# A change to a kernel

A Trainium2 kernel in raw Bass. Each change is traced through the code before it is run; then its result is given, and at the end why.

## The inputs

From the reference program:

~~~python
kernel_name = 'mk_xattn_ffn_d1_seqx_r4_665f51'
~~~

The reference program's inputs, by name, type and shape:

~~~text
x: float32 [16, 256, 256]
ctx_1024: float32 [16, 256, 256]
L0_xattn_Wq: float32 [256, 256]
L0_xattn_bq: float32 [256]
L0_xattn_Wk: float32 [256, 256]
L0_xattn_bk: float32 [256]
L0_xattn_Wv: float32 [256, 256]
L0_xattn_bv: float32 [256]
L0_ffn_Wg: float32 [256, 8]
L0_ffn_W1: float32 [8, 256, 1024]
L0_ffn_b1: float32 [8, 1024]
L0_ffn_W2: float32 [8, 1024, 256]
L0_ffn_b2: float32 [8, 256]
~~~

## The kernel

This version passes the check below. Parts that the changes do not touch are left out, as marked.

~~~python
import math
from contextlib import ExitStack
import numpy as np
import concourse.bass as bass
from concourse import mybir
F32 = mybir.dt.float32
F16 = mybir.dt.float16
BF16 = mybir.dt.bfloat16
I32 = mybir.dt.int32
ALU = mybir.AluOpType
ACT = mybir.ActivationFunctionType
AX = mybir.AxisListType
P = 128
def build(nc, x_d, ctx_d, wq_d, bq_d, wk_d, bk_d, wv_d, bv_d, wg_d, w1_d, b1_d, w2_d, b2_d, out_d):
    B, S, D = x_d.shape
    E, _, FF = w1_d.shape
    N = B * S
    K = max(N * 2 // E, 1)
# ... lines 19 to 24 left out
    KT = K // P
# ... lines 26 to 44 left out
    SLOW = 7
    BASE_UP = [sum(1.5 * x for x in STEP[:r]) for r in range(SLOW + 1)]
    HOTS = 4
# ... lines 48 to 52 left out
    with ExitStack() as stack:
        def sb(name, shape, dt=F32):
            return stack.enter_context(nc.sbuf_tensor(name, shape, dt))
# ... lines 56 to 58 left out
        ident = sb("ident", [P, P])
        before16 = sb("before16", [P, P], BF16)
        same16 = sb("same16", [P, P], BF16)
# ... lines 62 to 65 left out
        iota16 = sb("iota16", [P, P], F16)
        iota8 = sb("iota8", [P, KT], F16)
        rowno = sb("rowno", [P, NT, KT], F16)
        mhalf = sb("mhalf", [P, 2, TP])
        eps = sb("eps", [P, TP])
        act_tick = sb("act_tick", [P, 1]); dve_tick = sb("dve_tick", [P, 4]); pool_tick = sb("pool_tick", [P, KT + 1])
        w_hi = sb("w_hi", [P, DC, D], F16)
        w_lo = sb("w_lo", [P, DC, D], F16)
        wg = sb("wg", [P, DC, E])
        wgc = sb("wgc", [P, DC, E])
        wg16 = sb("wg16", [P, DC, 2 * E], F16)
# ... lines 77 to 81 left out
        m_w = [sb(f"m_w{i}", [P, DC, D], F16) for i in "hl"]
# ... lines 83 to 90 left out
        xrow = sb("xrow", [P, TP, 2, D], F16)
# ... lines 92 to 94 left out
        xT = [sb(f"xT{i}", [P, DC, PAIR], F16) for i in "hl"]
        cT = [sb(f"cT{i}", [P, DC, PAIR], F16) for i in "hl"]
        gT = [sb(f"gT{i}", [P, DC, PAIR], F16) for i in "hl"]
        v = [sb(f"v{i}", [P, 2, TP, D], F16) for i in "hl"]
        prob = sb("prob", [P, TP, S])
        pT = [sb(f"pT{i}", [P, SC, PAIR], F16) for i in "hl"]
# ... lines 101 to 111 left out
        c128 = sb("c128", [P, 1], BF16)
# ... lines 113 to 115 left out
        slow_at = sb("slow_at", [P, SLOW + 1, 3])
        slow_base = sb("slow_base", [P, SLOW + 1])
        slow_thr = sb("slow_thr", [P, 3])
        slow_sign = sb("slow_sign", [P, 3])
        slow_sum = sb("slow_sum", [P, SLOW])
# ... lines 121 to 147 left out
        lo_e = sb("lo_e", [P, NT, 2], F16)
        hi_e = sb("hi_e", [P, NT, 2], F16)
        oneh = sb("oneh", [P, NT, P], F16)
        inhi = sb("inhi", [P, NT, KT], F16)
        val = sb("val", [P, NT, KT], F16)
# ... lines 153 to 157 left out
        ex16 = ex[:].bitcast(F16)
        exT = sb("exT", [P, 2 * DC, K], F16)
        w1r = sb("w1r", [P, DC, FF]); w2r = sb("w2r", [P, FC, D])
        w1 = [sb(f"w1{i}", [P, DC, FF], F16) for i in "hl"]
        w2 = [sb(f"w2{i}", [P, FC, D], F16) for i in "hl"]
        b1e = sb("b1e", [P, FC])
        b2e = sb("b2e", [P, D])
        g32 = sb("g32", [P, 2, PAIR])
        hid = [xres[:, i * NT // 2:(i + 1) * NT // 2, :].bitcast(F16).rearrange("p t d -> p (t d)")
               .rearrange("p (f k) -> p f k", f=FC) for i in range(2)]
        yt = sb("yt", [P, 2, D])
        yo = sb("yo", [P, KT, D])
        b2g = sb("b2g", [P, D]); gfs = sb("gfs", [P, 1])
        w_raw = ex[:].rearrange("p t d -> p (t d)")[:, 0:3 * DC * D].rearrange("p (w c d) -> p w c d", w=3, c=DC)
        prep = [yo[:].rearrange("p t d -> p (t d)")[:, i * DC * D:(i + 1) * DC * D] for i in range(3)]
# ... lines 173 to 185 stand in the diff
            ln1_st var_s rstd_s ln1_nmr xn_rdy xbv wg_hi_s wg_lo_s
            x_tr x_hi x_lo c_tr c_hi c_lo g_mm g_hi g_lo v_mm v_hi v_lo
            s_mm s_max s_nb s_exp s_ri p_tr p_hi p_lo o_mm o_ev
            ln2_st late_st late_rstd ln2_nmr xn2_pool xn2_rdy row_hi row_lo row_t st_x1 st_xn st_x6
            x2_tr x2_ev l_mm l_ev
# ... lines 191 to 199 stand in the diff
            for n in range(NP + 2):
                body(n, n)
        def runs(n, k, shift):
            return 0 <= k - shift < NP
        LD_X, LD_C = (s["ld_x0"], s["ld_x1"]), (s["ld_c0"], s["ld_c1"])
        def landed(n):
            return 16 * (n // 2 + 1)
        def half(a, h):
# ... lines 208 to 213 left out
        def _(sp):
# ... lines 215 to 218 left out
            for i, w_d in enumerate((wq_d, wk_d)):
                sp.dma_start(w_raw[:, i], w_d.rearrange("(c p) e -> p c e", p=P)).then_inc(s["ld_wqk"], 16)
            sp.dma_start(ctx[:, 0, 0:2], cv[:, 0:2, :]).then_inc(s["ld_half"], 16)
            sp.dma_start(ctx[:, 0, 2:TP], cv[:, 2:TP, :]).then_inc(LD_C[0], 16)
            for i in range(2):
                if i:
                    sp.wait_ge(LD_C[0], landed(0))
                    sp.dma_start(ctx[:, 1], cv[:, TP:2 * TP, :]).then_inc(LD_C[1], 16)
                sp.dma_start(xres[:, i * TP:(i + 1) * TP, :], xv[:, i * TP:(i + 1) * TP, :]).then_inc(LD_X[i], 16)
            sp.dma_start(bv_bc[:], bv_d.partition_broadcast(P)).then_inc(s["ld_bv"], 16)
            def store_x1(i):
                part = slice(i * NT // ST_X1, (i + 1) * NT // ST_X1)
                sp.wait_ge(s["o_ev"], (i + 1) * NT // ST_X1)
                sp.dma_start(ov[:, part, :], xres[:, part, :]).then_inc(s["st_x1"], 16)
            def body(n, k):
                if n + 2 < NP:
                    sp.wait_ge(s["c_tr"], n + 2)
                    sp.dma_start(ctx[:, n % 2], cv[:, tiles(n + 2), :]).then_inc(LD_C[n % 2], 16)
                    sp.wait_ge(s["ln1_st"], 2 * (n + 1))
                    sp.dma_start(xres[:, tiles(n + 2), :], xv[:, tiles(n + 2), :]).then_inc(LD_X[n % 2], 16)
                if k == 1:
                    sp.dma_start(w2r[:, :, :], w2_d[0].rearrange("(c p) d -> p c d", p=P)).then_inc(s["ld_w2"], 16)
                if k == 3:
                    sp.dma_start(w1r[:, :, :], w1_d[0].rearrange("(c p) f -> p c f", p=P)).then_inc(s["ld_w1"], 16)
                if n == NP - 2:
                    for e in range(E):
                        sp.dma_start(b2_bc[:, e, :], b2_d[e, :].partition_broadcast(P)).then_inc(s["ld_b2"], 16)
# ... lines 246 to 248 left out
                if n == NP + 1:
                    sp.wait_ge(s["gate_r"], 2)
                    sp.dma_start(rv[:, :, D:D + E], gate[:, :, :]).then_inc(s["st_gate"], 16)
                if runs(n, k, 2):
                    sp.wait_ge(s["row_lo"], TP * (n - 1))
                    if n - 2 < LAST:
                        if n >= 3:
                            sp.wait_ge(s["l_mm"], n - 2)
                        for t in range(TP):
                            sp.dma_start_transpose(x2T[:, :, t * P:(t + 1) * P], xrow[:, t].rearrange("p a d -> p (a d)")).then_inc(s["row_t"], 16)
                    rows = xrow6 if n - 2 == LAST else xrow[:]
                    sp.dma_start(rv[:, tiles(n - 2), 0:D], rows.rearrange("p t a d -> p t (a d)").bitcast(F32)
                                 ).then_inc(s["st_x6" if n - 2 == LAST else "st_xn"], 16)
                if NP - 2 <= n < NP:
                    store_x1(n - (NP - 2))
            phase_a(body)
# ... lines 265 to 270 stand in the diff
                        sp.wait_ge(s["h_mm"], 2 * FC * (e - 1) + FC * (h + 1))
                    for t in range(h * KT // 2, (h + 1) * KT // 2):
                        sp.dma_start_transpose(exT[:, :, t * P:(t + 1) * P], ex16[:, t, 0:2 * D]).then_inc(s[ext], 16)
            def next_w1(e):
                sp.wait_ge(s["w1_lo_s"], 4 * e)
                sp.dma_start(w1r[:, :, :], w1_d[e].rearrange("(c p) f -> p c f", p=P)).then_inc(s["ld_w1"], 16)
            rows_T(0, True)
            next_w1(1)
            for e in range(1, E):
                sp.wait_ge(s["w2_lo_s"], 4 * e)
                sp.dma_start(w2r[:, :, :], w2_d[e].rearrange("(c p) f -> p c f", p=P)).then_inc(s["ld_w2"], 16)
# ... lines 282 to 284 left out
            sp.wait_ge(s["sc_done"], 16 * KT * E)
            sp.wait_ge(s["st_x1"], 16 * ST_X1)
            sp.wait_ge(s["st_xn"], 16 * (NP - 1))
            sp.wait_ge(s["st_x6"], 16)
            sp.wait_ge(s["st_gate"], 16)
        @block.gpsimd
        def _(pool):
            pool.memset(ident[:], 0.0).then_inc(s["const0"], 1)
# ... lines 293 to 295 left out
            pool.affine_select(out=ident[:], in_=ident[:], compare_op=ALU.not_equal, fill=1.0, base=0,
# ... lines 297 to 302 left out
            pool.memset(eps[:], EPS).then_inc(s["const1"], 1)
# ... lines 304 to 313 left out
            def scales(i, first, second):
# ... lines 315 to 318 left out
                if second:
                    pool.wait_ge(s["ln2_st"], 2 * (i - 2))
                which = slice(0 if first else 1, 2 if second else 1)
                pool.tensor_scalar(rstd12[:, which].rearrange("p w (a b) -> p (w a) b", a=2),
                                   st12[:, which].rearrange("p w a k -> p (w a) k")[:, :, 2:6:3],
                                   1.0 / (D * XS * XS), EPS / (XS * XS), ALU.mult, ALU.add).then_inc(s["var_s"], 1)
# ... lines 325 to 327 left out
                if first:
                    pool.tensor_tensor(pairs_of(nmr1), st1[:, :, 1:6:3], rstd1.rearrange("p (a b) -> p a b", a=2), ALU.mult).then_inc(s["ln1_nmr"], 1)
                    pool.wait_ge(s["ln1_nmr"], 2 * i + 1)
                    pool.tensor_scalar(nmr1[:], nmr1[:], -1.0, XS, ALU.mult, ALU.add).then_inc(s["ln1_nmr"], 1)
            def late_rstd(m):
                i = m - LAST
                pool.wait_ge(s["late_st"], 2 * (i + 1))
                pool.tensor_scalar(pairs_of(rstd2L[:, i]), st2L[:, i, :, 2:6:3], 1.0 / (D * XS * XS), EPS / (XS * XS), ALU.mult, ALU.add).then_inc(s["late_rstd"], 1)
                pool.wait_ge(s["late_rstd"], 2 * i + 1)
                pool.tensor_tensor(rstd2L[:, i], rstd2L[:, i], mhalf[:, 0], ALU.pow).then_inc(s["late_rstd"], 1)
            def add_bv(n):
                pool.wait_ge(s["xn_rdy"], TP * (n + 1))
                pool.tensor_tensor(xres[:, tiles(n), :], xres[:, tiles(n), :], bv_bc[:].unsqueeze(1).broadcast_to([P, TP, D]), ALU.add).then_inc(s["xbv"], 1)
# ... lines 341 to 357 left out
                    pool.tensor_scalar(xn2[:, m % 2, t], xres[:, m * TP + t], st2[:, t // 2, 1 + 3 * (t % 2):2 + 3 * (t % 2)], rstd2[:, t:t + 1],
                                       ALU.subtract, ALU.mult).then_inc(s["xn2_pool"], 1)
                pool.wait_ge(s["xn2_pool"], TP * (m + 1))
                split_rows(m)
            pool.wait_ge(s["const1"], 5)
            scales(0, True, False)
            pool.iota(iota16[:], [[1, P]], base=0, channel_multiplier=0,
                      allow_small_or_imprecise_dtypes=True).then_inc(s["const3"], 1)
# ... lines 366 to 372 stand in the diff
            pool.memset(reset[:, :, 0:1], 0.0)
            pool.memset(reset[:, :, 1:NT], 1.0)
            pool.memset(cnt7[:, :, 7:8], float(N))
            pool.wait_ge(s["const3"], 2)
            for r in range(R1):
                pool.memset(gain7[:, :, r + r // HI1, 0:7], STEP1[r])
                pool.tensor_scalar(apart7[:, r], digits[:], STEP1[r], 0.0, ALU.mult, ALU.add)
            pool.memset(gain7[:, :, 0:HI1 + 2:HI1 + 1, 7:8], 0.0)
            for r in range(SLOW):
                for c in range(3):
                    pool.memset(slow_at[:, r, c:c + 1], BASE_UP[r] + (c + 1) * STEP[r] - 0.5)
            pool.memset(slow_at[:, SLOW], BASE_UP[SLOW])
            pool.memset(slow_base[:, 0:1], 0.0)
            pool.memset(most[:], float(N - 2 * K + 1))
            for r in range(SLOW, ROUNDS):
# ... lines 388 to 391 left out
            pool.memset(c128[:], 128.0).then_inc(s["const3"], 1)
# ... lines 393 to 400 left out
                    late_rstd(LAST)
                    split_rows(LAST, 0, TP - 1)
                if n == NP + 1:
                    late_rstd(LAST + 1)
                    split_rows(LAST, TP - 1, TP)
                    split_rows(LAST + 1)
            phase_a(body)
            rows_out = out_d.rearrange("b s d -> (b s) d")
# ... lines 409 to 422 stand in the diff
                    pool.indirect_dma_start(out=ex[:, t, :], out_offset=None, in_=rows_d,
                                            in_offset=bass.IndirectOffsetOnAxis(ap=ids[:, t:t + 1], axis=0)
                                            ).then_inc(s["gat_b" if t >= KT // 2 else f"gat_{t}" if first else "gat_a"], 16)
            def scatter(e, first, last=False):
                if not first:
                    pool.wait_ge(s["sc_done"], 16 * KT * e)
                for t in range(KT):
                    if last and t == KT - 1:
                        pool.wait_ge(s["y_last"], 1)
                    else:
                        pool.wait_ge(s["y_o"], KT * e + t + 1)
                    if not (first or last):
                        pool.wait_ge(s["tick_s"], KT * (e - 1) + t + 1)
                    if not last:
                        pool.tensor_tensor(pool_tick[:, t + 1:t + 2], eps[:, 0:1], eps[:, 0:1], ALU.add).then_inc(s["tick_s"], 1)
                    pool.indirect_dma_start(out=rows_out, out_offset=bass.IndirectOffsetOnAxis(ap=ids_s[:, t:t + 1], axis=0),
                                            in_=yo[:, t, :], in_offset=None, compute_op=ALU.add).then_inc(s["sc_done"], 16)
# ... lines 440 to 445 stand in the diff
            scatter(0, True)
            with pool.Fori(1, E - 1) as e:
                gather(e + 1, False)
                scatter(e, False)
            scatter(E - 1, False, True)
        @block.scalar
        def _(act):
            def hi(dst, src, mm, done, count, scale=1.0, bias=0.0, func=ACT.Identity):
# ... lines 454 to 468 left out
            def x1_evict(m):
                for h in range(2):
                    act.wait_ge(s["x2_tr"], 2 * (m - LAST) + h + 1)
                    act.activation(half(x1T[m - LAST], h), by_half(C_, h), ACT.Copy).then_inc(s["x2_ev"], 1)
            def evict_v(n):
                if n < NP - 1:
                    act.wait_ge(s["v_mm"], n + 1)
                    act.activation(v[0][:, n % 2], D_[:].rearrange("p a (b d) -> p (a b) d", d=D), ACT.Identity).then_inc(s["v_hi"], 1)
                else:
                    for h in range(2):
                        act.wait_ge(s["v_mm"], n + 1 + h)
                        act.activation(v[0][:, n % 2, 2 * h:2 * h + 2], D_[:, h, :].rearrange("p (b d) -> p b d", d=D), ACT.Identity).then_inc(s["v_hi"], 1)
            def w1_hi(e, c):
                act.activation(w1[0][:, c], w1r[:, c], ACT.Copy, scale=FS).then_inc(s["w1_hi_s"], 1)
# ... lines 483 to 488 left out
            act.activation(bcol[:], A_[:, 1, 0:NB1 + 2 * DC], ACT.Copy).then_inc(s["b_col"], 1)
            hi(wkT[0].rearrange("p c d -> p (c d)"), B_[:, 1, :], "wqk_tr", "wk_hi", 2, scale=AS)
            hi(wqcT[0], wqc, "wqc_s", "wqc_hi", DC)
            hi(half(cT[0], 0), by_half(C_, 0), "c_tr", "c_hi", 1, scale=XS)
            hi(w_hi[:], w_raw[:, 2], "ld_wv", "w_hi_s", 16, scale=AS)
            hi(half(cT[0], 1), by_half(C_, 1), "c_tr", "c_hi", 2, scale=XS)
# ... lines 495 to 497 left out
            def body(n, k):
                if n == NP - 1:
                    hi(xT[0][:], C_[:], "x_tr", "x_hi", n + 1)
# ... lines 501 to 506 left out
                if k == 0:
                    act.wait_ge(s["ld_wg"], 16)
                    act.activation(wg16[:, :, 0:E], wg[:], ACT.Copy, scale=AS).then_inc(s["wg_hi_s"], 1)
# ... lines 510 to 515 left out
                if runs(n, k, -1):
                    hi(xT[0][:], C_[:], "x_tr", "x_hi", n + 1)
# ... lines 518 to 525 left out
                if k >= NP:
                    x1_evict(n - 2)
                    if n == NP:
                        act.activation(act_tick[:], eps[:, 0:1], ACT.Sigmoid)
                        apply_ln2(LAST)
                if runs(n, k, 0):
# ... lines 532 to 534 left out
                    for h in range(2):
# ... lines 536 to 538 left out
                        for t in range(2 * h, 2 * h + 2):
                            act.activation(prob[:, t, :], D_[:, t // 2, (t % 2) * S:(t % 2 + 1) * S], ACT.Exp,
# ... lines 541 to 550 left out
            act.activation(khi[:], kint[:, 0].rearrange("p (a b) -> p a b", a=2), ACT.Copy).then_inc(s["khi_s"], 1)
            act.wait_ge(s["khi_s"], 1)
            act.wait_ge(s["const3"], 3)
            def slow_sum_up(r):
                act.wait_ge(s["slow_mm"], r)
                act.activation(slow_sign[:], B_[:, 1, 0:3], ACT.Sign, bias=most[:], scale=-1.0,
                               accum_out=slow_sum[:, r - 1:r]).then_inc(s["slow_s"], 1)
                act.wait_ge(s["slow_s"], 3 * r - 1)
                act.activation(slow_base[:, r:r + 1], slow_sum[:, r - 1:r], ACT.Identity, bias=slow_base[:, r - 1:r],
                               scale=0.5 * STEP[r - 1]).then_inc(s["slow_s"], 1)
                act.wait_ge(s["slow_s"], 3 * r)
            for r in range(SLOW):
                if r:
                    slow_sum_up(r)
                act.activation(slow_thr[:], slow_at[:, r], ACT.Identity, bias=slow_base[:, r:r + 1]).then_inc(s["slow_s"], 1)
                act.wait_ge(s["slow_s"], 3 * r + 1)
# ... lines 567 to 570 left out
                if r == 2:
                    act.wait_ge(s["kint_s"], 2)
                    act.activation(klo[:], kint[:, 1].rearrange("p (a b) -> p a b", a=2), ACT.Copy,
                                   scale=1.0 / (1 << LO_BITS)).then_inc(s["klo_s"], 1)
            slow_sum_up(SLOW)
            act.activation(gain[:, SLOW, 3:4], slow_at[:, SLOW, 0:1], ACT.Identity, bias=slow_base[:, SLOW:SLOW + 1]).then_inc(s["slow_s"], 1)
            act.activation(act_tick[:], eps[:, 0:1], ACT.Gelu)
            def layer1(e, first):
                act.wait_ge(s["b1e_s"], e + 1)
                for u in range(2 * FC):
                    h, f = u // FC, u % FC
                    act.wait_ge(s["h_mm"], 2 * FC * e + u + 1)
                    src = bank[(u % 4) // 2][:, u % 2, :]
                    if not (first and u < 2):
                        act.wait_ge(s["h_lo"], 2 * FC * e + u - 1)
                    act.activation(g32[:, u % 2, :], src, ACT.Gelu, bias=b1e[:, f:f + 1],
                                   scale=1.0 / (XS * FS))
                    if not first and f == 0:
                        act.wait_ge(s["y_mm"], KT * (e - 1) + (KT // 2) * (h + 1))
                    act.activation(hid[0][:, f, h * 512:(h + 1) * 512], src, ACT.Gelu, bias=b1e[:, f:f + 1],
                                   scale=1.0 / (XS * FS)).then_inc(s["h_hi"], 1)
            def layer2(e, first, last):
                act.wait_ge(s["ge_s"], e + 1)
                if not first:
                    act.wait_ge(s["sc_done"], 16 * KT * e)
                if not last:
                    act.wait_ge(s["ld_w1"], 16 * (e + 2))
                if last:
                    act.wait_ge(s["b2e_s"], e + 1)
                    act.activation(b2g[:], b2e[:], ACT.Copy, scale=ge[:, KT - 1:KT]).then_inc(s["b2g_s"], 1)
                for t in range(KT - 1 if last else KT):
                    if not last and t < DC:
# ... lines 603 to 611 stand in the diff
            with act.Fori(1, E - 1) as e:
                layer1(e, False)
                layer2(e, False, False)
            layer1(E - 1, False)
            layer2(E - 1, False, True)
        @block.vector
        def _(dve):
            def stats(n, st, a, h):
# ... lines 620 to 631 left out
            def search_constants():
# ... lines 633 to 635 left out
                dve.tensor_scalar(same16[:], apart[:], 0.0, None, ALU.is_equal).then_inc(s["same_s"], 1)
                dve.wait_ge(s["same_s"], 1)
                dve.wait_ge(s["const1"], 6)
                dve.tensor_tensor(order16[:, 0], same16[:], before16[:], ALU.mult).then_inc(s["early_s"], 1)
                dve.tensor_copy(order16[:, 1:4], same16[:, :].unsqueeze(1).broadcast_to([P, 3, P])).then_inc(s["early_s"], 1)
# ... lines 641 to 658 left out
            dve.tensor_reduce(wq_sum[:], B_[:, 0, :].rearrange("p (c d) -> p c d", c=DC), AX.X, ALU.add).then_inc(s["wq_off_s"], 1)
# ... lines 660 to 662 left out
            dve.scalar_tensor_tensor(wq_off[:], wq_sum[:], -1.0 / D, bq256[:], ALU.mult, ALU.add).then_inc(s["wq_off_s"], 1)
            dve.wait_ge(s["wq_off_s"], 3)
            for c in range(DC):
                dve.tensor_scalar(wqc[:, c, :], B_[:, 0, c * D:(c + 1) * D], wq_off[:, c:c + 1], AS, ALU.add, ALU.mult).then_inc(s["wqc_s"], 1)
# ... lines 667 to 669 left out
            lo(half(cT[1], 0), by_half(C_, 0), half(cT[0], 0), "c_hi", 1, "c_lo", XS)
            lo(w_lo[:], w_raw[:, 2], w_hi[:], "w_hi_s", 1, "w_lo_s", AS)
            lo(half(cT[1], 1), by_half(C_, 1), half(cT[0], 1), "c_hi", 2, "c_lo", XS)
# ... lines 673 to 680 left out
            def body(n, k):
# ... lines 682 to 686 left out
                def low_v():
                    if n < NP - 1:
                        lo(v[1][:, n % 2], D_[:].rearrange("p a (b d) -> p (a b) d", d=D), v[0][:, n % 2], "v_hi", n + 1, "v_lo")
                    else:
                        for h in range(2):
                            lo(v[1][:, n % 2, 2 * h:2 * h + 2], D_[:, h, :].rearrange("p (b d) -> p b d", d=D),
# ... lines 693 to 709 left out
                def late_logit(m):
                    i = m - LAST
                    src = (D_[:, 1, 0:TP * E], B_[:, 0, 0:TP * E])[i]
# ... lines 713 to 715 left out
                def add_attended(t):
# ... lines 717 to 719 left out
                    dve.scalar_tensor_tensor(xt, A_[:, t // 2, (t % 2) * D:(t % 2 + 1) * D], rinv[:, t:t + 1], xt,
                                             ALU.mult, ALU.add).then_inc(s["o_ev"], 1)
                def row_max():
                    for h in range(2):
# ... lines 724 to 726 left out
                        dve.tensor_reduce(nmax[:, 2 * h:2 * h + 2], D_[:, h, :].rearrange("p (b k) -> p b k", k=S), AX.X, ALU.max, negate=True).then_inc(s["s_max"], 1)
# ... lines 728 to 732 left out
                if n == NP - 1:
                    lo(xT[1][:], C_[:], xT[0][:], "x_hi", n + 1, "x_lo")
                if runs(n, k, 0):
                    for c in range(DC):
                        dve.wait_ge(s["g_hi"], DC * n + c + 1)
                        dve.scalar_tensor_tensor(gT[1][:, c, :], A_[:, c, :], ub[:, c:c + 1], gT[0][:, c, :],
                                                 ALU.add, ALU.subtract).then_inc(s["g_lo"], 1)
# ... lines 740 to 747 left out
                if runs(n, k, -1):
                    lo(xT[1][:], C_[:], xT[0][:], "x_hi", n + 1, "x_lo")
# ... lines 750 to 775 left out
                if 0 <= n - 3 < LAST:
                    src = D_ if n == NP else C_
                    dve.wait_ge(s["l_mm"], NP - 1 if n == NP else n - 2)
                    dve.tensor_reduce(logit[:, tiles(n - 3), :], src[:, 0, 0:2 * TP * E].rearrange("p (t a e) -> p t e a", a=2, e=E),
                                      AX.X, ALU.add).then_inc(s["l_ev"], 1)
                if n == NP - 1:
                    dve.wait_ge(s["u_mm"], 2)
                    dve.scalar_tensor_tensor(wgc[:], C_[:, 1, 0:E].unsqueeze(1).broadcast_to([P, DC, E]), -1.0 / D, wg[:],
                                             ALU.mult, ALU.add).then_inc(s["wgc_s"], 1)
# ... lines 785 to 804 left out
            def digit(e, r):
# ... lines 806 to 808 left out
                dve.tensor_reduce(cnt7[:, e, 0:7], folded[:, 0:7 * NT // FOLD].rearrange("p (j t) -> p j t", j=7), AX.X, ALU.add).then_inc(THR[e], 1)
# ... lines 810 to 813 left out
            def relative(e):
                dve.wait_ge(s["k01_s"], 4)
                dve.scalar_tensor_tensor(krel01[:, e], khi01[:, e], gain7[:, e, HI1, 7:8], klo01[:, e], ALU.subtract, ALU.add).then_inc(s["k01_s"], 1)
                dve.wait_ge(s["k01_s"], 5 + 4 * e)
            def selected(e):
# ... lines 819 to 822 left out
                dve.tensor_tensor_scan(upto01[:, e].rearrange("p a t -> p (a t)"), reset[:].rearrange("p a t -> p (a t)"),
                                       above01[:, e].rearrange("p a t -> p (a t)"), 0.0, ALU.mult, ALU.add).then_inc(s["k01_s"], 1)
# ... lines 825 to 861 left out
            def digit_all(r):
                b = r + r // HI_ROUNDS
                dve.wait_ge(s["srch_mm"], r - SLOW + 1)
                dve.scalar_tensor_tensor(passed[:], D_[:, 1, 0:4], float(K), gain[:, b, :], ALU.is_ge, ALU.mult,
                                         accum_out=gain[:, b + 1, 3:4]).then_inc(s["thr_s"], 1)
                dve.wait_ge(s["thr_s"], r - SLOW + 1)
                if r == HI_ROUNDS - 1:
                    dve.wait_ge(s["klo_s"], 1)
                    dve.scalar_tensor_tensor(krel[:], khi[:], gain[:, HI_ROUNDS, 3:4], klo[:], ALU.subtract, ALU.add).then_inc(s["krel_s"], 1)
# ... lines 871 to 874 left out
            def behind_unit(u):
                i, step = divmod(u - 1, 3)
                if u == 1:
                    dve.wait_ge(s["slow_s"], 3 * SLOW + 1)
                if step == 0:
                    if i:
                        digit_all(SLOW + i - 1)
                    compare_all(SLOW + i, 0)
                    compare_all(SLOW + i, 1)
                elif step == 1:
                    compare_all(SLOW + i, 2)
            def threshold():
# ... lines 887 to 892 left out
                for a, op in enumerate((ALU.is_gt, ALU.is_equal)):
                    for h in range(2):
                        dve.tensor_scalar(junk[:, 2 * a + h, 0], keyT[:, h], kth, None, op, ALU.add,
                                          accum_out=tot[:, a, h:h + 1]).then_inc(s["tot_s"], 1)
                dve.wait_ge(s["kq_mm"], 1)
                kb = D_[:, 0, 0:E].unsqueeze(1).broadcast_to([P, NT, E])
# ... lines 899 to 912 left out
            def split_places(c, e0, e1):
                if e1 <= FIRST:
                    marked = above01[:, e0]
                    dve.wait_ge(s["off_mm"], c)
                    dve.scalar_tensor_tensor(place01[:, e0], C_[:, e0, 0:2 * NT].rearrange("p (a t) -> p a t", a=2), NOWHERE, marked,
                                             ALU.subtract, ALU.mult).then_inc(s["pos_a"], 1)
                    dve.wait_ge(s["pos_a"], c)
                    dve.scalar_tensor_tensor(pos[:, :, e0:e1].rearrange("p t o -> p (t o)"), place01[:, e0, 0], NOWHERE, place01[:, e0, 1],
                                             ALU.add, ALU.add).then_inc(s["pos_s"], 1)
                else:
                    dve.wait_ge(s["pref_mm"], 1)
                    dve.scalar_tensor_tensor(place[:, :, :, e0:e1].rearrange("p a t e -> p (a t) e"),
                                             D_[:, 1, :].rearrange("p (x e) -> p x e", e=E)[:, :, e0:e1], NOWHERE,
# ... lines 926 to 928 left out
                    dve.scalar_tensor_tensor(pos[:, :, e0:e1], place[:, 0, :, e0:e1], NOWHERE, place[:, 1, :, e0:e1],
                                             ALU.add, ALU.add).then_inc(s["pos_s"], 1)
# ... lines 931 to 936 left out
            def places(e, first):
                if not first:
                    dve.wait_ge(s["id_mm"], e)
                dve.tensor_copy(lo_e[:], loi[:, :, bass.ds(e, 1)].broadcast_to([P, NT, 2])).then_inc(s["lo_s"], 1)
                dve.tensor_copy(hi_e[:], hii[:, :, bass.ds(e, 1)].broadcast_to([P, NT, 2])).then_inc(s["hi_s"], 1)
                dve.wait_ge(s["hi_s"], 2 * e + 1)
                dve.tensor_tensor(inhi[:].rearrange("p t (k o) -> p t k o", o=2),
                                  iota8[:].rearrange("p (k o) -> p k o", o=2).unsqueeze(1).broadcast_to([P, NT, KT // 2, 2]),
                                  hi_e[:].unsqueeze(2).broadcast_to([P, NT, KT // 2, 2]), ALU.is_equal).then_inc(s["hi_s"], 1)
                dve.wait_ge(s["hi_s"], 2 * e + 2)
                dve.tensor_tensor(val[:], inhi[:], rowno[:], ALU.mult).then_inc(s["val_s"], 1)
                dve.wait_ge(s["lo_s"], e + 1)
            def onehot(j):
                part = slice(NT // HOTS * j, NT // HOTS * (j + 1))
                dve.tensor_tensor(oneh[:, part].rearrange("p t (k o) -> p t k o", o=2),
                                  iota16[:].rearrange("p (k o) -> p k o", o=2).unsqueeze(1).broadcast_to([P, NT // HOTS, P // 2, 2]),
                                  lo_e[:, part].unsqueeze(2).broadcast_to([P, NT // HOTS, P // 2, 2]),
                                  ALU.is_equal).then_inc(s["hot_s"], 1)
            def first_list():
                dve.wait_ge(s["id_mm"], 1)
                dve.tensor_scalar(ids[:], D_[:, 0, 0:KT], float(N // 2), None, ALU.add).then_inc(s["ids_s_"], 1)
            def read_list(e):
                dve.wait_ge(s["id_mm"], e + 1)
                dve.wait_ge(s["ids_s_"], e)
                dve.tensor_copy(idp[:], D_[:, 0, 0:KT]).then_inc(s["id_ev"], 1)
            def ids_of(e):
                dve.wait_ge(s["id_ev"], e)
                dve.wait_ge(s["idss_s"], e)
                dve.tensor_scalar(ids[:], idp[:], float(N // 2), None, ALU.add).then_inc(s["ids_s_"], 1)
            def keep(e, first):
                if first:
                    for t in range(KT // 2):
                        dve.wait_ge(s[f"gat_{t}"], 16)
                else:
                    dve.wait_ge(s["gat_a"], 8 * KT * e)
                dve.wait_ge(s["gat_b"], 8 * KT * (e + 1))
                if not first:
                    dve.wait_ge(s["y_o"], KT * e)
                    dve.wait_ge(s["sc_done"], 16 * KT * e)
                dve.tensor_copy(ids_s[:], ids[:]).then_inc(s["idss_s"], 1)
                dve.tensor_copy(ge[:], ex[:, :, bass.ds(D + e, 1)].rearrange("p t o -> p (t o)")).then_inc(s["ge_s"], 1)
                dve.tensor_copy(b2e[:], b2_bc[:, bass.ds(e, 1), :].rearrange("p o d -> p (o d)")).then_inc(s["b2e_s"], 1)
            def b1_of(e, first):
                if not first:
                    dve.wait_ge(s["h_hi"], 2 * FC * e)
                dve.tensor_copy(b1e[:], bcol[:, bass.ds(e * FC, FC)]).then_inc(s["b1e_s"], 1)
            def w2_split(e, j):
                if j == 0:
                    dve.wait_ge(s["ld_w2"], 16 * (e + 1))
                    dve.wait_ge(s["y_mm"], KT * e)
                w2_hi(e, j)
                w2_lo(e, j)
            def expert(e, first, next1, next2):
                b1_of(e, first)
                for u in range(2 * FC):
                    h, f = u // FC, u % FC
                    dve.wait_ge(s["h_hi"], 2 * FC * e + u + 1)
                    dve.tensor_tensor(hid[1][:, f, h * 512:(h + 1) * 512], g32[:, u % 2, :], hid[0][:, f, h * 512:(h + 1) * 512],
                                      ALU.subtract).then_inc(s["h_lo"], 1)
# ... lines 996 to 1005 left out
                if not next1:
                    dve.wait_ge(s["ge_s"], e + 1)
                    dve.tensor_scalar(gfs[:], ge[:, KT - 1:KT], 1.0 / FS, None, ALU.mult).then_inc(s["gfs_s"], 1)
                for t in range(KT):
                    if not next1 and t == KT - 1:
                        dve.wait_ge(s["gfs_s"], 1)
                        dve.wait_ge(s["b2g_s"], 1)
                        dve.wait_ge(s["sc_done"], 16 * KT * e)
                    dve.wait_ge(s["y_mm"], KT * e + t + 1)
                    if not next1 and t == KT - 1:
                        dve.scalar_tensor_tensor(yo[:, t, :], C_[:, t % 2, 0:D], gfs[:], b2g[:], ALU.mult, ALU.add).then_inc(s["y_last"], 1)
# ... lines 1017 to 1019 left out
                    if not (first and t < 2):
                        dve.wait_ge(s["y_o"], KT * e + t - 1)
                    dve.scalar_tensor_tensor(yt[:, t % 2, :], C_[:, t % 2, 0:D], 1.0 / FS, b2e[:],
                                             ALU.mult, ALU.add).then_inc(s["y_t"], 1)
# ... lines 1024 to 1027 left out
                    if next2:
# ... lines 1029 to 1033 left out
                        elif not first and KT - 1 - HOTS <= t < KT - 1:
                            onehot(t - (KT - 1 - HOTS))
            dve.wait_ge(s["const2"], 4)
            places(0, True)
            dve.wait_ge(s["const3"], 1)
            for j in range(HOTS):
                onehot(j)
            digit(1, Q1)
            first_list()
            relative(1)
            for r in range(Q1 + 1, R1):
# ... lines 1045 to 1056 stand in the diff
            dve.wait_ge(s["ld_b2"], 16 * E)
            expert(0, True, True, True)
            with dve.Fori(1, E - 2) as e:
                expert(e, False, True, True)
            expert(E - 2, False, True, False)
            expert(E - 1, False, False, False)
        @block.tensor
        def _(pe):
            def pairs(out, lhs, rhs, chunks, at=-1, between=None):
# ... lines 1066 to 1071 left out
            def transposes(out, src, t0, t1):
                for t in range(t0, t1):
                    for c in range(DC):
                        last = pe.transpose(out[:, c, t * P:(t + 1) * P], src[:, t, c * P:(c + 1) * P], ident[:])
                return last
            def x_transposes(n):
                for h in range(2):
                    pe.wait_ge(s["xn_rdy"], TP * n + 2 * h + 2)
                    last = transposes(C_, xn, 2 * h, 2 * h + 2)
                last.then_inc(s["x_tr"], 1)
            def half_T(out, src, h):
                for t in range(2):
                    for c in range(2):
                        last = pe.transpose(out[:, h, (2 * c + t) * P:(2 * c + t + 1) * P],
                                            src[:, 2 * h + t, c * P:(c + 1) * P], ident[:])
# ... lines 1087 to 1093 left out
            keep_awake(D_[:, 0, 0:P], before16[:], 24)
            pe.wait_ge(s["ld_wqk"], 32)
            for i in range(2):
                for c in range(DC):
                    for e in range(DC):
                        last = pe.transpose(B_[:, i, e * D + c * P:e * D + (c + 1) * P], w_raw[:, i, c, e * P:(e + 1) * P], ident[:])
                last.then_inc(s["wqk_tr"], 1)
                if i == 0:
                    pe.wait_ge(s["ld_b"], 48)
                    pe.transpose(A_[:, 1, 0:NR], brow[:], ident[0:NR, 0:NR]).then_inc(s["b_tr"], 1)
            keep_awake(D_[:, 0, 0:P], before16[:], 8)
            for h in range(2):
                pe.wait_ge(LD_C[0] if h else s["ld_half"], 16)
                half_T(C_, ctx[:, 0], h).then_inc(s["c_tr"], 1)
# ... lines 1108 to 1134 left out
            def project_v(n):
                if n == 0:
                    pe.wait_ge(s["w_lo_s"], 1)
                for t in range(TP):
                    if n == 0 and t % 2 == 0:
                        pe.wait_ge(s["c_lo"], t // 2 + 1)
                    last = pairs(D_[:, t // 2, (t % 2) * D:(t % 2 + 1) * D], lambda a, d: cT[a][:, d, t * P:(t + 1) * P],
# ... lines 1142 to 1144 left out
            def router(m):
                pe.wait_ge(s["row_t"], 16 * TP * (m + 1))
                pe.wait_ge(s["wg_lo_s"], 1)
                to = C_
                if m + 3 < NP:
                    pe.wait_ge(s["x_lo"], m + 4)
                else:
                    pe.wait_ge(s["s_exp"], TP * NP)
                    to = D_
# ... lines 1154 to 1174 left out
            def score(n):
                pe.wait_ge(s["g_lo"], DC * (n + 1))
                pe.wait_ge(s["x_lo"], n + 1)
                for t in range(TP):
# ... lines 1179 to 1181 left out
                    last = pairs(D_[:, t // 2, (t % 2) * S:(t % 2 + 1) * S], lambda a, e: xT[a][:, e, t * P:(t + 1) * P],
# ... lines 1183 to 1189 left out
            def x1_transposes(m):
# ... lines 1191 to 1195 left out
                for h in range(2):
                    pe.wait_ge(s["o_ev"], TP * m + 2 * h + 2)
                    half_T(C_, xres[:, m * TP:(m + 1) * TP], h).then_inc(s["x2_tr"], 1)
            def router_sums():
                pe.wait_ge(s["ld_wg"], 16)
                pe.wait_ge(s["const1"], 6)
                for d in range(DC):
                    last = pe.matmul(C_[:, 1, 0:E], onesf[:], wg[:, d, :], start=d == 0, stop=d == DC - 1)
                last.then_inc(s["u_mm"], 1)
            def late_router(m, h):
                to = (D_[:, 1], B_[:, 0])[m - LAST]
# ... lines 1207 to 1254 left out
            for h in range(2):
                last = pe.transpose(A_[:, 0, h * P:(h + 1) * P], logit[:, h * HT:(h + 1) * HT, :].rearrange("p t e -> p (t e)"), ident[:])
# ... lines 1257 to 1261 left out
            def fold(e, r):
                folded = A_[:, 1] if e and r < Q1 else B_[:, 0]
                pe.wait_ge(s[f"cmp_{e}"], r + 1)
                for q in range(FOLD):
                    last = pe.matmul(folded[:, 0:7 * NT // FOLD], ones16[:],
                                     cmp7[:, e, :, q * NT // FOLD:(q + 1) * NT // FOLD], start=q == 0, stop=q == FOLD - 1)
                last.then_inc(s[f"fold_{e}"], 1)
            def slow_count(r):
                pe.wait_ge(s["slow_sgn"], 3 * (r + 1))
                pe.matmul(B_[:, 1, 0:3], same16[:], slow_cnt[:], start=True, stop=True).then_inc(s["slow_mm"], 1)
            def ranks(e):
                to, marked, run = C_[:, e], above01[:, e], upto01[:, e]
                pe.wait_ge(s["k01_s"], 7 + 4 * e)
                pe.matmul(to[:, 0:2 * NT], since16[:], marked.rearrange("p a t -> p (a t)"), start=True, stop=False, skip_group_check=True)
                pe.wait_ge(s["k01_s"], 8 + 4 * e)
                pe.matmul(to[:, 0:2 * NT], ones16[:], run.rearrange("p a t -> p (a t)"), start=False, stop=False, skip_group_check=True)
                pe.matmul(to[:, NT:2 * NT], ones16[:], run[:, 0, NT - 1:NT].broadcast_to([P, NT]), start=False, stop=True,
                          skip_group_check=True).then_inc(s["off_mm"], 1)
            for r in range(R1):
                fold(0, r)
                if r == 1:
                    fold(1, 0)
                if r >= 4 and r % 2 == 0:
                    fold(1, r // 2 - 1)
# ... lines 1286 to 1288 left out
            fold(1, Q1)
            slow_count(4)
            def count_all(r):
                pe.wait_ge(s["srch_cmp"], 3 * (r - SLOW + 1))
                pe.matmul(D_[:, 1, 0:3], same16[:], cnt[:], start=True, stop=True, skip_group_check=True).then_inc(s["srch_mm"], 1)
            def spread_threshold():
                pe.wait_ge(s["kq_s"], 1)
                pe.wait_ge(s["id_ev"], 1)
                pe.matmul(D_[:, 0, 0:E], onesf[:], kth_q[:], start=True, stop=True).then_inc(s["kq_mm"], 1)
            def prefix():
                pe.wait_ge(s["tot_s"], 4)
                pe.wait_ge(s["thr_s"], ROUNDS - SLOW)
                for j in range(4):
                    pe.matmul(D_[:, 1, j * P:], tot[:, j // 2, j % 2:j % 2 + 1].broadcast_to([P, P]), order[:, 0:(4 - j) * P],
                              start=j == 0, stop=False)
                pe.wait_ge(s["tot_s"], 6)
                pe.matmul(D_[:, 1, :], before16[:], above[:].rearrange("p a t e -> p (a t e)"), start=False, stop=True).then_inc(s["pref_mm"], 1)
            def inside_unit(u):
                if u in (6, 9, 12, 15):
                    count_all(SLOW + u // 3 - 2)
# ... lines 1309 to 1315 left out
            def list_part(e, j):
                if j == 0:
                    pe.wait_ge(s["val_s"], e + 1)
                pe.wait_ge(s["hot_s"], HOTS * e + j + 1)
                for t in range(NT // HOTS * j, NT // HOTS * (j + 1)):
                    last = pe.matmul(D_[:, 0, 0:KT], oneh[:, t], val[:, t], start=t == 0, stop=t == NT - 1)
                if j == HOTS - 1:
                    last.then_inc(s["id_mm"], 1)
            def list_of(e):
# ... lines 1325 to 1337 stand in the diff
                             lambda b, c: exT[:, DC * b + c, cols], DC)
            def expert(e, first, next1, next2):
                pe.wait_ge(s["w1_lo_s"], 4 * (e + 1))
                for u in range(2 * FC):
                    h, f = u // FC, u % FC
                    if first and u < EARLY:
                        early_unit(f, 1).then_inc(s["h_mm"], 1)
                        continue
                    if f == 0:
                        pe.wait_ge(s["ext_b" if h else "ext_a"], 8 * KT * (e + h))
                    if not (first and u < 4):
                        pe.wait_ge(s["h_hi"], 2 * FC * e + u - 3)
# ... lines 1350 to 1354 left out
                    pairs(bank[(u % 4) // 2][:, u % 2, :], lambda a, c: w1[a][:, c, f * P:(f + 1) * P],
                          lambda b, c: exT[:, DC * b + c, h * 512:(h + 1) * 512], DC,
                          2 if first else -1, lambda: inside_unit(u)).then_inc(s["h_mm"], 1)
                pe.wait_ge(s["w2_lo_s"], 4 * (e + 1))
                for t in range(KT):
                    if t % (KT // 2) == 0:
                        pe.wait_ge(s["h_lo"], 2 * FC * e + FC * (t // (KT // 2) + 1))
                    if not (first and t < 2):
                        pe.wait_ge(s["y_t"], KT * e + t - 1)
                    pairs(C_[:, t % 2, 0:D], lambda a, f: hid[a][:, f, t * P:(t + 1) * P],
                          lambda b, f: w2[b][:, f, :], FC,
                          (14, 20, 20, 20, 14, 6, -1, -1)[t] if first else -1, lambda: inside_tile(t)).then_inc(s["y_mm"], 1)
            def awake(times):
                keep_awake(D_[:, 1, 0:2 * P], order16[:, 0:2].rearrange("p a k -> p (a k)"), times)
            list_part(0, 0)
            list_part(0, 1)
            slow_count(5)
            list_part(0, 2)
# ... lines 1373 to 1401 stand in the diff
            expert(E - 2, False, True, False)
            expert(E - 1, False, False, False)
INS = ["x", "ctx_1024", "L0_xattn_Wq", "L0_xattn_bq", "L0_xattn_Wk", "L0_xattn_bk", "L0_xattn_Wv", "L0_xattn_bv",
       "L0_ffn_Wg", "L0_ffn_W1", "L0_ffn_b1", "L0_ffn_W2", "L0_ffn_b2"]
def kernel(**inputs):
    import concourse.bacc as bacc
    from concourse.bass_utils import run_bass_kernel_spmd
    nc = bacc.Bacc("TRN2", target_bir_lowering=False, num_devices=1)
# ... lines 1410 to 1418 left out
~~~

## The check

Each version is built for the chip and then run in the instruction-level simulator with its race detector on. The run must end, and the outputs must be finite and agree with the reference within bounds. A version can fail by a data race, a semaphore race, a deadlock, NaN or inf, wrong values, a read of memory that it has not written, or a refusal by the build. The simulator fills memory that was never written with NaN and refuses most reads of bytes that still belong to an earlier tile.

## Change 1, to the kernel above

~~~diff
--- before.py
+++ after.py
@@ -173,13 +173,11 @@
         wqc = prep[0].rearrange("p (c d) -> p c d", c=DC)
         wqcT, wkT = ([b.bitcast(F16)[:, i * DC * D:(i + 1) * DC * D].rearrange("p (c d) -> p c d", c=DC) for i in range(2)]
                      for b in prep[1:])
-        ident16 = sb("ident16", [P, P], F16)
         x1T = [g32, prob[:].rearrange("p (a b) k -> p a (b k)", a=2)]
         xrow6 = yo[:].rearrange("p t d -> p (t d)")[:, KT * D // 2:].bitcast(F16).rearrange("p (t a d) -> p t a d", t=TP, a=2)
         x2T = yo[:].rearrange("p t d -> p (t d)").bitcast(F16)[:, 0:4 * PAIR].rearrange("p (c k) -> p c k", c=4)
         bank = [stack.enter_context(nc.psum_tensor(f"bank{i}", [P, 2, 512], F32)) for i in range(4)]
         A_, B_, C_, D_ = bank
-        rowT16 = [a.bitcast(F16)[:, 0:4 * P] for a in (C_[:, 0, :], C_[:, 1, :], D_[:, 1, :], C_[:, 0, :])]
         names = """ld_x0 ld_x1 ld_wqk ld_wv ld_wg ld_b ld_bv ld_b2 ld_c0 ld_c1 ld_half const0 const1 const2 const3 and_s same_s
             w_hi_s w_lo_s b_tr b_col wqk_tr wq_off_s wqc_s wqc_hi wqc_lo wk_hi wk_lo
             m_mm m_hi m_lo u_mm ub_s wgc_s
@@ -191,9 +189,9 @@
             gate_r st_gate key_tr key_ev kint_s khi_s klo_s krel_s thr_s srch_cmp srch_mm t12i_s kth_s
             k01_s cmp_0 cmp_1 fold_0 fold_1 thr_0 thr_1 slow_mm slow_s slow_sgn off_mm
             kq_s kq_mm tot_s pref_mm pos_a pos_s split_i early_s
-            lo_s hot_s hi_s val_s id_mm id_ev ids_s_ idss_s gat_a gat_b gat_0 gat_1 gat_2 gat_3 ge_s ident16_s ex_tr ex0_act ex0_dve ext_a ext_b
+            lo_s hot_s hi_s val_s id_mm id_ev ids_s_ idss_s gat_a gat_b gat_0 gat_1 gat_2 gat_3 ge_s ext_0 ext_1 ext_a ext_b
             ld_w1 ld_w2 w1_hi_s w1_lo_s w2_hi_s w2_lo_s b1e_s b2e_s
-            h_mm h_hi h_lo y_mm y_t y_o b2g_s gfs_s y_last sc_done tick_g tick_s""".split()
+            h_mm h_hi h_lo y_mm y_t y_o b2g_s gfs_s y_last sc_done tick_0 tick_g tick_s""".split()
         s = {n: sem(n) for n in names}
         block = stack.enter_context(nc.Block())
         def phase_a(body):
@@ -265,6 +263,9 @@
             def rows_T(e, first):
                 for h, (gat, ext) in enumerate((("gat_a", "ext_a"), ("gat_b", "ext_b"))):
                     if first and h == 0:
+                        for t in range(KT // 2):
+                            sp.wait_ge(s[f"gat_{t}"], 16)
+                            sp.dma_start_transpose(exT[:, :, t * P:(t + 1) * P], ex16[:, t, 0:2 * D]).then_inc(s[f"ext_{t // 2}"], 16)
                         continue
                     sp.wait_ge(s[gat], 8 * KT * (e + h))
                     if not first:
@@ -366,7 +367,6 @@
             scales(1, True, False)
             pool.wait_ge(s["ld_bv"], 16)
             add_bv(0)
-            pool.tensor_copy(ident16[:], ident[:]).then_inc(s["ident16_s"], 1)
             pool.iota(digits[:], [[1, 8]], base=1, channel_multiplier=0,
                       allow_small_or_imprecise_dtypes=True).then_inc(s["const3"], 1)
             pool.memset(ones16[:], 1.0)
@@ -409,14 +409,17 @@
             def gather(e, first, second=False):
                 pool.wait_ge(s["ids_s_"], e + 1)
                 if second:
-                    pool.wait_ge(s["ex_tr"], KT // 2)
+                    pool.wait_ge(s["ext_0"], 8 * KT // 2)
+                    pool.wait_ge(s["ext_1"], 8 * KT // 2)
                     pool.wait_ge(s["ext_b"], 8 * KT)
                 elif not first:
                     pool.wait_ge(s["ext_a"], 8 * KT * (e - 1))
                     pool.wait_ge(s["ext_b"], 8 * KT * e)
                 if not first:
                     pool.wait_ge(s["ge_s"], e)
-                    if not second:
+                    if second:
+                        pool.wait_ge(s["tick_0"], 1)
+                    else:
                         pool.wait_ge(s["tick_g"], e - 1)
                     pool.tensor_tensor(pool_tick[:, 0:1], eps[:, 0:1], eps[:, 0:1], ALU.add).then_inc(s["tick_g"], 1)
                 for t in range(KT):
@@ -440,6 +443,8 @@
             pool.wait_ge(s["st_xn"], 16 * (NP - 1))
             pool.wait_ge(s["st_x6"], 16)
             pool.wait_ge(s["st_gate"], 16)
+            pool.wait_ge(s["hot_s"], HOTS)
+            pool.tensor_tensor(pool_tick[:, 0:1], eps[:, 0:1], eps[:, 0:1], ALU.add).then_inc(s["tick_0"], 1)
             gather(0, True)
             pool.wait_ge(s["st_x1"], 16 * ST_X1)
             gather(1, False, True)
@@ -603,9 +608,6 @@
                         w1_hi(e + 1, t)
                     act.wait_ge(s["y_t"], KT * e + t + 1)
                     act.activation(yo[:, t, :], yt[:, t % 2, :], ACT.Copy, scale=ge[:, t:t + 1]).then_inc(s["y_o"], 1)
-            for t in range(2):
-                act.wait_ge(s["ex_tr"], t + 1)
-                act.activation(exT[:, :, t * P:(t + 1) * P], rowT16[t].rearrange("p (c k) -> p c k", c=4), ACT.Copy).then_inc(s["ex0_act"], 1)
             act.wait_ge(s["st_x1"], 16 * ST_X1)
             layer1(0, True)
             layer2(0, True, False)
@@ -1045,12 +1047,7 @@
                 compare(1, r)
                 digit(1, r)
             selected(1)
-            def evict_rows(t):
-                dve.wait_ge(s["ex_tr"], t + 1)
-                dve.tensor_copy(exT[:, :, t * P:(t + 1) * P], rowT16[t].rearrange("p (c k) -> p c k", c=4)).then_inc(s["ex0_dve"], 1)
-            evict_rows(2)
             split_places(2, 1, 2)
-            evict_rows(3)
             places(1, False)
             for j in range(HOTS):
                 onehot(j)
@@ -1325,13 +1322,6 @@
                 pe.wait_ge(s["id_ev"], e - 1)
                 for j in range(HOTS):
                     list_part(e, j)
-            def row_transposes(t):
-                pe.wait_ge(s[f"gat_{t}"], 16)
-                if t == 3:
-                    pe.wait_ge(s["ex0_act"], 1)
-                for c in range(4):
-                    last = pe.transpose(rowT16[t][:, c * P:(c + 1) * P], ex16[:, t, c * P:(c + 1) * P], ident16[:])
-                last.then_inc(s["ex_tr"], 1)
             def early_unit(f, q):
                 cols = slice(q * 256, (q + 1) * 256)
                 return pairs(bank[f // 2][:, f % 2, cols], lambda a, c: w1[a][:, c, f * P:(f + 1) * P],
@@ -1373,29 +1363,25 @@
             list_part(0, 3)
             awake(4)
             fold(1, 5)
+            awake(4)
+            fold(1, 6)
             slow_count(6)
-            awake(5)
-            fold(1, 6)
-            awake(5)
+            awake(4)
             fold(1, 7)
             awake(4)
-            pe.wait_ge(s["ident16_s"], 1)
-            row_transposes(0)
             fold(1, 8)
-            awake(5)
-            row_transposes(1)
+            awake(4)
+            fold(1, 9)
+            awake(6)
+            pe.matmul(D_[:, 1, 3:4], same16[:], c128[:], start=True, stop=True, skip_group_check=True)
             pe.wait_ge(s["w1_lo_s"], 4)
-            pe.wait_ge(s["ex0_act"], 2)
+            pe.wait_ge(s["ext_0"], 32)
             early_unit(0, 0)
-            fold(1, 9)
-            row_transposes(2)
             early_unit(1, 0)
             ranks(1)
-            row_transposes(3)
             for f in range(2, EARLY):
                 early_unit(f, 0)
-            pe.wait_ge(s["ex0_dve"], 2)
-            pe.matmul(D_[:, 1, 3:4], same16[:], c128[:], start=True, stop=True, skip_group_check=True)
+            pe.wait_ge(s["ext_1"], 32)
             expert(0, True, True, True)
             with pe.Fori(1, E - 2) as e:
                 expert(e, False, True, True)
~~~

### Trace

1. Hunks in order.
 - Setup: `ident16` and the PSUM views `rowT16` go.
 - Names: `ident16_s`, `ex_tr`, `ex0_act`, `ex0_dve` go; `ext_0`, `ext_1`, `tick_0` come.
 - SP `rows_T`: four crossbar transposes `ex16` -> `exT` for t in 0..3, counted on `ext_0`/`ext_1`.
 - Pool constants: the copy to `ident16` goes.
 - Pool `gather(1)`: waits on `ext_0`, `ext_1` and `tick_0`.
 - Pool before `gather(0)`: a wait on `hot_s` and a write of `pool_tick[:, 0:1]`.
 - ACT: two evictions into `exT` go.
 - DVE: `evict_rows(2)` and `evict_rows(3)` go.
 - PE: `row_transposes` goes.
 - PE tail: fillers are re-spaced, `slow_count(6)` moves behind `fold(1, 6)`, the `c128` matmul moves before the early units, and waits become `ext_0` and `ext_1` at 32.

2. Shapes. The tuple `(14, 20, 20, 20, 14, 6, -1, -1)[t]` has eight entries for `range(KT)`, so KT = 8. `rowT16` and the four chunks give 2*DC = 4, so DC = 2 and D = 256. Each transpose takes [128, 512] fp16 into `exT[:, :, t*P:(t+1)*P]`, [128, 4, 128]. This is the form used for t = 4..7. Two-byte data, SBUF destination, partition count a multiple of 16, issued from SP: legal by the Trainium skill's DMA page.

3. Semaphore values. t = 0, 1 put 32 on `ext_0`; t = 2, 3 put 32 on `ext_1`. `gather(1)` waits `8 * KT // 2` = 32 on each, and PE waits 32. Two DMAs share each semaphore, where the skill warns about intermediate counts. Only the full sum is waited for, and nothing else increments either name, so 32 means both landed. `ext_b` gets 4*16 = 64 = `8 * KT`. `ext_a` is still first raised by `rows_T(1)`: expert 1 waits 64 and four transposes give 64; expert 0 skips the wait because u = 0 takes the EARLY branch.

4. Does each transpose read gathered bytes? `sp.wait_ge(s[f"gat_{t}"], 16)` precedes it, and `gather(0, True)` puts 16 on `gat_t` for t < 4. Is `ex` overwritten too early? `gather(1)` waits both counts, `ext_b` and `ge_s` >= 1. Closed.

5. Transpose streams: two descriptor streams in flight corrupt each other by the skill. All printed transposes are from SP; Pool issues plain indirect DMAs. One stream, closed.

6. Readers of `exT`. `early_unit(f, 0)` reads columns 0:256, t = 0 and 1, after `ext_0` >= 32. `early_unit(f, 1)` and later h = 0 units read up to 512, after `ext_1` >= 32. h = 1 waits `ext_b` 64. Overwrites by `rows_T(1)` wait on `h_mm` as before. Closed.

7. Deadlock through `hot_s`? Pool waits for 4. DVE issues four `onehot(j)` after `places(0, True)` and `const3` >= 1; Pool raised that much earlier. `gather(0)` waits `ids_s_` >= 1 from `first_list`, also independent of `tick_0`. SP's new waits need the gathers, which need `st_xn`, `st_x6`, `st_gate`, all issued in SP's `phase_a` before `rows_T`. PE waits on `ext_0` only after fold(1, 9), and `ids_s_` needs only `list_part(0, 3)`, issued earlier. No cycle.

8. `pool_tick[:, 0:1]`: the first write raises `tick_0`; the second waits `tick_0` >= 1 and raises `tick_g` to 1; `gather(2)` waits `tick_g` >= 1. Write after write is ordered throughout. `scatter` uses columns 1 to 8.

9. `slow_count(6)` waits `slow_sgn` >= 21. ACT's r = 6 signs need `slow_mm` >= 6, from `slow_count(5)`, issued earlier. It writes `B_[:, 1]`, the folds here `B_[:, 0]`, another bank. ACT read `B_[:, 1]` for `slow_sum_up(6)` before those signs. `fold(1, 6)` needs only `cmp_1`. Closed.

10. The `c128` matmul writes `D_[:, 1, 3:4]`. Could a filler overwrite it? `awake` writes `D_[:, 1, 0:2*P]`, but none is called after it. `count_all` writes 0:3 with start; by the skill that clears bits, not data, so column 3 stays for `digit_all`. Is `c128` written? ACT waits `const3` >= 3, raised with its memset, before signs that PE already waited for. Closed.

11. C banks. `ranks(1)` writes `C_[:, 1]`; the row views no longer use it. `split_places(2, 1, 2)` waits `off_mm`. The next C writer is layer 2, behind `h_lo`, later on DVE than that read. Closed.

12. Bank A and `B_[:, 0]`. Folds 5 to 9 use `B_[:, 0]`, since `fold(1, Q1)` came earlier. `early_unit(1, 0)` writes `A_[:, 1]`, whose DVE digits are behind the later `cmp_1` waits. `early_unit(2, 0)` writes `B_[:, 0]` after `ranks(1)`, whose `k01_s` waits follow digit 9 on DVE. Closed.

13. `B_[:, 1]`: ACT reads it last in `slow_sum_up(SLOW)`, after `slow_mm` >= 7. Formerly `ex0_act` >= 2 put that read before all early units. Does anything order it now? `cmp_1` and `k01_s` come from DVE, whose printed wait on `slow_s` is in `behind_unit`; `ext_0` comes by SP and Pool; `w1_lo_s` depends on ACT work printed nowhere after `slow_sum_up(SLOW)`. No printed wait orders it. The first write of `B_[:, 1]` is `early_unit(3, 0)` if EARLY is 4, or main unit 3 if EARLY is 3.

14. EARLY's value is left out. The guard `if not (first and u < 4)` after the `u < EARLY` `continue` matters only when EARLY is below 4; `range(2, EARLY)` then suggests 3. In that case unit 3 passes the left-out lines 1350 to 1354, which sit just before its matmul and may hold the wait on `slow_s`. The deciding lines are left out, so a race is possible but not shown.

15. Removed consumers: no printed line still names `ident16`, `rowT16`, `ex_tr`, `ex0_act`, `ex0_dve` or `ident16_s`. Memory falls by 256 bytes per partition and semaphores by one.

16. Weighing: the counts, `exT` reads, `ex` reuse and tick chain all close. The riskiest access is the first expert write of `B_[:, 1]` against ACT's last slow-count read; a failure there would be a data race. The riskiest new access is PE's read of `exT`, closed by `pe.wait_ge(s["ext_0"], 32)` and `pe.wait_ge(s["ext_1"], 32)`. The forecast is a pass, with the bank question as the remaining doubt.

Verdict before the run: it passes the check (chance of passing: 66 in 100).

### Result

The version failed with a data race.

~~~text
PsumBankConflict: PSUM bank conflict (core 0): PE WRITE(bank1) and the earlier Activation READ(bank1) both use PSUM bank 3, partitions 0-31, and nothing orders them: the earlier instruction is Activation instruction #210 and engine PE is only synchronized with Activation instructions through #209.
Prior Instruction I-1234 : ACT Activation wait:S[slow_mm]>=7 out=[dt.float32@slow_sign_set:[[3, 128], [1, 3]], dt.float32@slow_sum_set+6:[[7, 128], [1, 1]]] in=[dt.float32@bank1_set+512:[[1024, 128], [1, 3]], dt.float32@most_set:[[1, 128], [1, 1]], -1, 0] func=ActivationFunctionType.Sign  update:S[slow_s]++1
Current Instruction I-4159 :  PE Matmult out=[dt.float32@bank1_set+512:[[1024, 128], [1, 256]]] in=[dt.float16@exT_set:[[4096, 128], [1, 256]], dt.float16@w1h_set+384:[[2048, 128], [1, 128]]] start_tensor_calc=True stop_tensor_calc=False tile_size=(128, 128) tile_position=(0, 0) 
~~~

## Trying a fix

Step 13 found this. PSUM bank 3 is `B_[:, 1]` (`bank1`+512); ACT #210 waits `slow_mm` >= 7 in `slow_sum_up(SLOW)`. Weight offset 384 = 3*P and 256 columns name `early_unit(3, 0)`. Removing `ex0_act` >= 2 unordered them; PE needs `slow_s` >= 3*7-1 = 20.

~~~diff
--- before.py
+++ after.py
@@ -1380,4 +1380,5 @@
             early_unit(1, 0)
             ranks(1)
+            pe.wait_ge(s["slow_s"], 3 * SLOW - 1)
             for f in range(2, EARLY):
                 early_unit(f, 0)
~~~

The Sign read itself raises `slow_s` to 20, so the new wait puts every later write of `B_[:, 1]` behind it. Increments 21 and 22 follow on ACT after its own wait for 20, so they do not race. ACT needs only `slow_count(6)`, already issued, hence no new cycle. Printed readers of the other banks stay ordered; a second dependence on a removed wait in a left-out line is the remaining risk. Chance of passing: 87 in 100.

The patched version passed the check.

The pass confirms that the missing order was the fault, and the run showed no second one; the patched version was not run on a chip. The patch cures the fault. It orders slightly more than the fault needs: `early_unit(2, 0)` writes `B_[:, 0]` and now waits too. The same wait inside the loop, taken only for unit 3, would stand directly before the first write of `B_[:, 1]` and leave unit 2 free of it.

## Why change 1 failed

The deciding rule is in the Trainium skill's PSUM page: two engines must be kept apart by bank and quadrant. In the passing kernel `pe.wait_ge(s["ex0_act"], 2)` stood before `early_unit(0, 0)`. ACT raised that count in evictions placed after `slow_sum_up(SLOW)`, whose own wait on `slow_s` required its Sign to have completed.

On a chip (not run), two engines in one bank and quadrant at once raise `PSUM_COLLISION` and can corrupt the read. A late Sign could also read expert values as counts. Intervening PE work makes this unlikely in time but orders nothing.

The trace in hindsight. Step 13 named the pair and the lost order, and wrote "No printed wait orders it." Step 14 then discounted it by suggesting that EARLY is 3, because the guard `if not (first and u < 4)` would otherwise be redundant. A redundant guard proves nothing about a constant; the run reached `early_unit(3, 0)`, so EARLY is above 3. Step 14 also let unseen lines before unit 3 possibly hold a `slow_s` wait.

The printed code gave the stronger evidence. The change deletes both PE waits on `ex0_act`, and the waits that PE adds are on DMA completions, while the wait on `w1_lo_s` is unchanged. Under either value of EARLY no printed line replaced the lost edge. Step 16 called this a remaining doubt and forecast a pass, where it should have forecast the data race. The counts in steps 3, 9 and 15 hold.

To carry over. When a wait on a semaphore is deleted, list every earlier access that the wait also ordered, not only the one it was named for. Each of them that conflicts with a later access still needs an edge, either one that is already there or a new one. In PSUM, accesses by two engines conflict when they share a bank and a quadrant.
